# A change to a kernel

A Trainium2 kernel in raw Bass. Each change is traced through the code before it is run; then its result is given, and at the end why.

## The inputs

From the reference program:

~~~python
kernel_name = 'mk_hybrid_d1_jaxref_r8_26ca5f'
~~~

The reference program's inputs, by name, type and shape:

~~~text
L0_attn_a_x: float32 [16, 256, 128]
L0_attn_a_log_A_real: float32 [128, 64]
L0_attn_a_A_imag: float32 [128, 64]
L0_attn_a_C_re: float32 [128, 64]
L0_attn_a_C_im: float32 [128, 64]
L0_attn_a_log_dt: float32 [128]
L0_attn_a_D: float32 [128]
L0_attn_a_ln_w: float32 [128]
L0_attn_a_ln_b: float32 [128]
L0_attn_b_Wqkv: float32 [128, 384]
L0_attn_b_Wout: float32 [128, 128]
L0_ffn_gate_w: float32 [128, 8]
L0_ffn_gate_b: float32 [8]
L0_ffn_w1: float32 [8, 128, 512]
L0_ffn_b1: float32 [8, 512]
L0_ffn_w2: float32 [8, 512, 128]
L0_ffn_b2: float32 [8, 128]
L0_ffn_ws1: float32 [128, 512]
L0_ffn_bs1: float32 [512]
L0_ffn_ws2: float32 [512, 128]
L0_ffn_bs2: float32 [128]
~~~

## The kernel

This version passes the check below. Parts that the changes do not touch are left out, as marked.

~~~python
from contextlib import ExitStack
import numpy as np
import concourse.bass as bass
from concourse import mybir
ALU = mybir.AluOpType
ACT = mybir.ActivationFunctionType
AX = mybir.AxisListType
F32 = mybir.dt.float32
F16 = mybir.dt.float16
BF16 = mybir.dt.bfloat16
I32 = mybir.dt.int32
P = 128
D = 128
NB, SEQ = 16, 256
NT = NB * SEQ // P
TPB = SEQ // P
BANK = 512
# ... lines 18 to 28 left out
NE, HID = 8, 512
NX = NE + 1
MT = HID // P
GT = BANK // P
NG = NT // GT
WS = 1024.0
UN = 8
TS = 2 * P
# ... lines 37 to 39 left out
GRP = 8
NGRP = NT // GRP
ROUTED_IN_ATTENTION = NGRP - 1
STRIDE = NT * P + TS
# ... lines 44 to 46 left out
GH, HG = 4, 4
# ... lines 48 to 51 left out
CT = 8
# ... lines 53 to 88 left out
def front_stage(nc, t):
    with ExitStack() as ctx:
        sem = stage_semaphores(nc, ctx, "c_")
        scratch = t.arena
        at = [0]
        def carve(*shape):
            n = int(np.prod(shape))
            v = scratch[:, at[0]:at[0] + n]
            at[0] += n
            if len(shape) == 2:
                v = v.rearrange("p (a b) -> p a b", b=shape[1])
            if len(shape) == 3:
                v = v.rearrange("p (a b c) -> p a b c", b=shape[1], c=shape[2])
            return v
# ... lines 103 to 130 left out
        ps = t.psum
# ... lines 132 to 158 left out
        up_mm, hidden, split, down_mm, merged, high, primed = (sem(n) for n in (
            "up_mm", "hidden", "split", "down_mm", "merged", "high", "primed"))
# ... lines 161 to 165 left out
        route = route_program(nc, t, sem, scratch[:, early_at + rows_words:])
# ... lines 167 to 175 left out
        def _(sp):
# ... lines 177 to 206 left out
            for r in regs:
                row = sp.snap(r, min_val=0, max_val=NE * STRIDE - TS)
# ... lines 209 to 214 left out
        def _(pool):
# ... lines 216 to 298 left out
        def _(act):
# ... lines 300 to 330 left out
            def normalise(g):
                act.wait_ge(x_nmr, g + 1)
                for i in range(GRP * g, GRP * g + GRP):
                    ins = nc.scalar.activation(XN[:, i, :], t.RES[:, i, :], ACT.Identity,
                                               bias=m_n.nmr[:, i:i + 1], scale=m_n.rstd[:, i:i + 1])
                ins.then_inc(xn_ready, 1)
# ... lines 337 to 347 left out
            def normal(g):
# ... lines 349 to 355 left out
                nc.scalar.activation(t.ROWS[:, s, 0:D], XN[:, s, :], ACT.Copy).then_inc(row_high, 1)
            def gelu(g):
                act.wait_ge(split, g + 1)
# ... lines 359 to 363 left out
                nc.scalar.activation(H16[:, g % 2, 0], HF[:, g % 2], ACT.Copy).then_inc(high, 1)
# ... lines 365 to 368 left out
            for q in range(4):
                act.wait_ge(kdig_mm, q + 1)
                nc.scalar.activation(KDIG[0:LF, :, 32 * q:32 * q + 32],
                                     ps[4 + q][0:LF, :].rearrange("a (h b) -> a b h", b=LF),
                                     ACT.Copy, scale=2.0).then_inc(kdig_sb, 1)
            normalise(1)
            act.wait_ge(klag_mm, 1)
            nc.scalar.activation(KLAG, ps[5][:, 0:SEQ].rearrange("p (t h) -> p t h", h=D), ACT.Copy).then_inc(klag_sb, 1)
# ... lines 377 to 383 left out
            for k in range(2):
                act.wait_ge(halves_mm, k + 1)
                nc.scalar.activation(t.XT[:, k, 0:GRP * P], ps[k].bitcast(F16), ACT.Copy).then_inc(halves, 1)
# ... lines 387 to 400 left out
        def _(pe):
# ... lines 402 to 427 left out
            def down(g):
                pe.wait_ge(split, g + 3)
                pe.wait_ge(merged, g + 1)
                for j in range(GT):
                    out = ps[4 + g % 2][:, D * j:D * j + D]
                    for m in range(MT):
                        js = slice(P * j, P * j + P)
# ... lines 435 to 439 left out
            def gate(g):
                if g == 0:
                    pe.wait_ge(halves, 2)
                else:
                    pe.wait_ge(turned[g], 16 * GRP)
                    route.logits_taken(pe, g - 1)
                    route.ranks_taken(pe, g - 1)
                route.gate(pe, g, ps[7])
# ... lines 448 to 504 left out
        def _(dve):
# ... lines 506 to 600 left out
            dve.sem_inc(split, 2)
# ... lines 602 to 633 left out
            def statistics(g):
                for tt in range(TPB):
                    dve.wait_ge(inv_mm, 2 * g + tt + 1)
                    for b in range(CB):
                        ins = dve.bn_stats(t.STATS[:, 4 * tt + b, :], CONV[2 * g + tt][:, D * b:D * b + D])
                link(ins)
                mg = rows_of(t.NRM, NT + 8 * g, NT + 8 * g + 8)
                norm_statistics(dve, link, t.STATS[:, 0:8, :], mg).then_inc(r_var, 1)
            def offsets(g):
                mg = rows_of(t.NRM, NT + 8 * g, NT + 8 * g + 8)
                dve.wait_ge(r_rstd, g + 1)
                stt(mg.nmr, mg.mean, -1.0, mg.rstd, ALU.mult, ALU.mult).then_inc(r_nmr, 1)
# ... lines 646 to 681 left out
            def split_step(g):
                dve.wait_ge(down_mm, g + 1)
                dve.wait_ge(high, g + 1)
                tt_(H16[:, g % 2, 1], HF[:, g % 2], H16[:, g % 2, 0], ALU.subtract).then_inc(split, 1)
# ... lines 686 to 744 left out
def tile_list(t, dve, link, E8, LISTS, ends_set, listed):
# ... lines 746 to 750 left out
    last = t.BASE[0:1, NGRP, :]
    link(tt(COUNT, last, t.BASE[0:1, 0, :], ALU.subtract))
    dve.tensor_copy(t.ENDS, last).then_inc(ends_set, 1)
# ... lines 754 to 772 left out
def route_program(nc, t, sem, scratch):
# ... lines 774 to 797 left out
    def gate(pe, g, bank):
        for j in range(GRP):
            s = slice(P * (GRP * g + j), P * (GRP * g + j + 1))
            for k, (x, w) in enumerate(((t.XTH, t.GWH), (t.XTL, t.GWH), (t.XTH, t.GWL))):
                ins = pe.matmul(bank[:, NE * j:NE * j + NE], x[:, s], w, start=(k == 0), stop=(k == 2))
        ins.then_inc(gate_mm, 1)
    def logits_taken(pe, g):
        pe.wait_ge(logits_read, g - part.first + 1)
    def rank(pe, g, bank):
        pe.wait_ge(zeroed, 1)
        pe.wait_ge(chosen_set, g - part.first + 1)
        pe.matmul(bank[:, 0:n + NE], t.BEFORE, CHOSEN.rearrange("p t e -> p (t e)"), start=True, stop=False, skip_group_check=True)
        for j in range(GRP):
            ins = pe.matmul(bank[:, NE * (j + 1):n + NE], t.ONES16,
                            CHOSEN[:, j:j + 1, :].broadcast_to([P, GRP - j, NE]),
                            start=False, stop=(j == GRP - 1), skip_group_check=True)
        ins.then_inc(rank_mm, 1)
# ... lines 815 to 830 left out
    def second(dve, g):
# ... lines 832 to 840 left out
    def positions(dve, g, bank):
# ... lines 842 to 845 left out
        dve.tensor_tensor(t.BASE[:, g + 1, :], bank[:, n:n + NE], base, ALU.add).then_inc(ranks_read, 1)
# ... lines 847 to 851 left out
    def dispatch_first(pool, g, tiles=range(GRP)):
        done = g - part.first
        pool.wait_ge(placed, done + 1)
        pool.wait_ge(iotas, 1 + 2 * done)
        for i in range(GRP * g + tiles.start, GRP * g + tiles.stop):
            nc.gpsimd.indirect_dma_start(xs, bass.IndirectOffsetOnAxis(ap=t.PLACE[:, 0, i:i + 1], axis=0),
                                         ROWI[:, i, :], None).then_inc(sent[i % GRP // (GRP // 2)], 16)
    def dispatch_second(pool, g, halves=range(2)):
# ... lines 860 to 872 left out
    def sent_all(pool, last):
        for h in range(2):
            pool.wait_ge(sent[h], 16 * GRP * (last - part.first))
    part.first = 0
    part.clear, part.gate, part.logits_taken, part.rank, part.ranks_taken = clear, gate, logits_taken, rank, ranks_taken
    part.largest, part.second, part.chosen = largest, second, chosen
    part.logits, part.select, part.positions, part.place = logits, select, positions, place
    part.dispatch, part.sent_all = dispatch, sent_all
    part.dispatch_first, part.dispatch_second = dispatch_first, dispatch_second
    return part
def batch_norm_program(nc, t, sem, route, first):
# ... lines 884 to 917 left out
    def turn(sp, c):
        sp.wait_ge(rows_set, c - first + 1)
        if c - first >= 4:
            landed(sp, c - 4)
        for i in range(TPB * c, TPB * c + TPB):
            sp.dma_start_transpose(t.XT[:, :, P * i:P * i + P], t.ROWS[:, i, 0:2 * D]).then_inc(turned[(c - first) % 4], 16)
    def landed(eng, c):
        eng.wait_ge(turned[(c - first) % 4], 16 * TPB * ((c - first) // 4 + 1))
    part.gpsimd, part.scalar, part.turn, part.landed = gpsimd, scalar, turn, landed
    return part
def shared_stage(nc, t, tag, first):
    with ExitStack() as ctx:
        sem = stage_semaphores(nc, ctx, f"x{tag}_")
        up_mm, hidden, split, down_mm, merged, high, primed = (sem(n) for n in (
# ... lines 932 to 940 left out
        at = t.arena[:, 4 * MT * BANK:]
# ... lines 942 to 944 left out
        route = route_program(nc, t, sem, at[:, 6 * NE + SLOTS * (NE + 2):])
        route.first = first
# ... lines 947 to 951 left out
        def _(sp):
# ... lines 953 to 959 left out
            for r in regs:
                row = sp.snap(r, min_val=0, max_val=NE * STRIDE - TS)
# ... lines 962 to 966 left out
        def _(pool):
# ... lines 968 to 977 left out
        def _(pe):
# ... lines 979 to 985 left out
            def down(g):
                pe.wait_ge(split, g + 3)
                pe.wait_ge(merged, g + 1)
                for j in range(GT):
                    out = t.psum[4 + g % 2][:, D * j:D * j + D]
                    for m in range(MT):
                        js = slice(P * j, P * j + P)
# ... lines 993 to 1001 left out
            def gate(g):
                pe.wait_ge(turned[g - first], 16 * len(fresh[g - first]))
                if g > first:
                    route.logits_taken(pe, g - 1)
                route.gate(pe, g, t.psum[6])
            def rank(g):
                if g > first:
                    route.ranks_taken(pe, g - 1)
                route.rank(pe, g, t.psum[7])
# ... lines 1011 to 1018 left out
        def _(act):
            def normal(f, tiles):
# ... lines 1021 to 1027 left out
                nc.scalar.activation(t.ROWS[:, s, 0:D], t.XN[:, s, :], ACT.Copy).then_inc(row_high, 1)
# ... lines 1029 to 1033 left out
            for g in range(NG):
                act.wait_ge(split, g + 1)
# ... lines 1036 to 1040 left out
        def _(dve):
# ... lines 1042 to 1047 left out
            dve.sem_inc(split, 2)
# ... lines 1049 to 1064 left out
            def split_step(g):
# ... lines 1066 to 1069 left out
                dve.tensor_tensor(H16[:, g % 2, 1], HF[:, g % 2], H16[:, g % 2, 0], ALU.subtract).then_inc(split, 1)
# ... lines 1071 to 1093 left out
def routed_program(nc, t, tag, sem, back_at):
    part = Bag()
    at = [0]
# ... lines 1097 to 1114 left out
    at[0] = back_at if back_at is not None else at[0]
    BACK = [carve(F32, 2, CT, D) for _ in range(NT // CT)]
# ... lines 1117 to 1120 left out
    up_mm, hidden, high, split, down_mm, y_set = (sem(n) for n in (
        "up_mm", "hidden", "high", "split", "down_mm", "y_set"))
    back_in, primed = [sem(f"back_in{i}") for i in range(NT // CT)], sem("primed")
    ps = t.psum
# ... lines 1125 to 1127 left out
    def after(eng, s, n):
        if not (isinstance(n, int) and n <= 0):
            eng.wait_ge(s, n)
# ... lines 1131 to 1145 left out
        tiles = xs.bitcast(F16)[:, 0:2 * D].rearrange("(s p) r -> s p r", p=TS)
# ... lines 1147 to 1172 left out
    def tensor(pe):
# ... lines 1174 to 1195 left out
        def body(k, first, last):
            mine = expert_values(pe, k, 0)
            late = expert_values(pe, k, 1)
# ... lines 1199 to 1220 left out
    def vector(dve):
        def take_out(k, i, e):
            n = k * UN + i
            after(dve, down_mm, n + 1)
            after(dve, y_out[i % 4], written(k, i) - 16 * NHALF)
            dve.tensor_tensor(Y[i % 4], ps[6 + i % 2][:, 0:NHALF * D].rearrange("p (h d) -> p h d", d=D),
                              t.B2[:, e, :].rearrange("p (o d) -> p o d", o=1).broadcast_to([P, NHALF, D]), ALU.add).then_inc(y_set, 1)
        def fetch_bias(i, e):
            dve.tensor_copy(BIAS[i % 4], t.B1[:, e, :]).then_inc(bias_set, 1)
        def body(k, first, last):
            ahead = expert_values(dve, k, 2)
            late = expert_values(dve, k, 1)
# ... lines 1233 to 1237 left out
            for i in range(tiles_of(last)):
# ... lines 1239 to 1243 left out
                dve.tensor_tensor(H16[i % 4][:, 1], HF[i % 2], H16[i % 4][:, 0], ALU.subtract).then_inc(split, 1)
# ... lines 1245 to 1264 left out
        ins = dve.scalar_tensor_tensor(res, routed.BACK[c][:, 0, i % CT], t.WEIGHT[:, 0, i:i + 1], res, ALU.mult, ALU.add)
    return ins
def weigh_second(nc, t, routed, c, tiles):
    for i in tiles:
        row = routed.BACK[c][:, 1, i % CT]
        ins = nc.scalar.activation(row, row, ACT.Copy, scale=t.WEIGHT[:, 1, i:i + 1])
    return ins
def last_stage(nc, t, store):
    with ExitStack() as ctx:
# ... lines 1274 to 1280 left out
        def _(sp):
# ... lines 1282 to 1287 left out
        def _(pool):
            routed.gpsimd(pool)
        @block.tensor
        def _(pe):
            routed.tensor(pe)
        @block.scalar
        def _(act):
# ... lines 1295 to 1300 left out
        def _(dve):
# ... lines 1302 to 1311 left out
def middle_program(nc, t, sem, routed):
    first_added, second_weighted, summed = sem("d_first_added"), sem("d_second_weighted"), sem("d_summed")
    link_step, stats_in, rooted, nmr = sem("d_link"), sem("d_stats"), sem("d_rooted"), sem("d_nmr")
    xn_act, xn_dve, turned, high, low = sem("d_xn_act"), sem("d_xn_dve"), sem("d_turned"), sem("d_high"), sem("d_low")
    part = Bag()
    part.low = low
# ... lines 1318 to 1326 left out
    def second(k):
# ... lines 1328 to 1335 left out
    def weigh(act, k):
        act.wait_ge(routed.back_in[chunk(k)], 32)
        weigh_second(nc, t, routed, chunk(k), tiles(k)).then_inc(second_weighted, 1)
    def first(dve, k):
        dve.wait_ge(routed.back_in[chunk(k)], 32)
        weigh_first(dve, t, routed, chunk(k), tiles(k)).then_inc(first_added, 1)
    def add(dve, k):
        dve.wait_ge(first_added, k + 1)
        dve.wait_ge(second_weighted, k + 1)
        dve.tensor_tensor(t.RES[:, rows(k), :], t.RES[:, rows(k), :], second(k), ALU.add).then_inc(summed, 1)
    def statistics(dve, k):
        dve.wait_ge(summed, k + 1)
        for i in tiles(k):
            ins = dve.bn_stats(t.RSTATS[:, i, :], t.RES[:, i, :])
        link_dve(dve, ins)
        norm_statistics(dve, lambda x: link_dve(dve, x), t.RSTATS[:, rows(k), :], numbers(k)).then_inc(stats_in, 1)
# ... lines 1352 to 1355 left out
    def offsets(dve, k):
        m = numbers(k)
        dve.wait_ge(rooted, k + 1)
        dve.scalar_tensor_tensor(m.nmr, m.mean, -1.0, m.rstd, ALU.mult, ALU.mult).then_inc(nmr, 1)
    def normal_dve(dve, k):
        m, first = numbers(k), PIECES[k][0]
# ... lines 1362 to 1367 left out
        m, first = numbers(k), PIECES[k][0]
# ... lines 1369 to 1373 left out
    def bank(q):
        return t.psum[4 + q] if q < 4 else t.psum[1]
    def turn(pe, q):
# ... lines 1377 to 1380 left out
        if q > 4:
            pe.wait_ge(low, q)
# ... lines 1383 to 1385 left out
    def highs(act, q):
        act.wait_ge(turned, q + 1)
        nc.scalar.activation(t.XTH[:, BANK * q:BANK * (q + 1)], bank(q), ACT.Copy).then_inc(high, 1)
    def lows(dve, q):
        dve.wait_ge(high, q + 1)
        s = slice(BANK * q, BANK * (q + 1))
        dve.tensor_tensor(t.XTL[:, s], bank(q), t.XTH[:, s], ALU.subtract).then_inc(low, 1)
    part.weigh, part.first, part.add, part.statistics, part.root = weigh, first, add, statistics, root
    part.offsets, part.normal_dve, part.normal = offsets, normal_dve, normal
    part.turn, part.highs, part.lows = turn, highs, lows
    return part
def attention_stage(nc, t):
    with ExitStack() as ctx:
        sem = stage_semaphores(nc, ctx, "a_")
        routed = routed_program(nc, t, "f", sem, ARENA - BACK_WORDS)
        middle = middle_program(nc, t, sem, routed)
        at = [0]
# ... lines 1403 to 1412 left out
        KST = [carve(F16, HG, SEQ) for _ in range(3)]
        DENSE = [carve(F16, 4, SEQ) for _ in range(2)]
        PR = [carve(F32, 3, BANK) for _ in range(2)]
# ... lines 1416 to 1427 stand in the diff
        XH = t.XTH.rearrange("p (b n) -> p b n", n=SEQ)
# ... lines 1429 to 1434 stand in the diff
            "proj", "v_mm", "highs_set", "parts", "vset", "m_mm", "m_red", "m16", "mt_mm", "mrow_set"))
        dense_out, qk_in = [sem(f"dense_out{i}") for i in range(2)], [sem(f"qk_in{i}") for i in range(3)]
        mrow_in = [sem(f"mrow_in{h}") for h in range(2)]
        (st_mm, exps, av_mm, ot_set, ft_mm, att, fa_mm, att_hi, att_lo, fo_mm, added) = (sem(n) for n in (
            "st_mm", "exps", "av_mm", "ot_set", "ft_mm", "att", "fa_mm", "att_hi", "att_lo", "fo_mm", "added"))
        block = ctx.enter_context(nc.Block())
        def after(eng, s, n):
            if not (isinstance(n, int) and n <= 0):
                eng.wait_ge(s, n)
        assert at[0] + ROUTE_WORDS <= ARENA - BACK_WORDS
# ... lines 1445 to 1456 stand in the diff
        def _(sp):
            for r in range(3):
                sp.dma_start(t.dram["spread"][r][:, 3], t.dram["fixed_rows"]).then_inc(consts_in, 16)
            routed.sync(sp)
            sp.wait_ge(consts_in, 48)
            sp.wait_ge(cleared, 8)
            def load_qk(c):
# ... lines 1464 to 1486 stand in the diff
                    load_qk(b + 2)
            body(-2, 0, STAGES[-2])
            pipeline(sp, body)
            for c in range(NB - 5, NB - 1):
                batches.landed(sp, c)
        @block.gpsimd
        def _(pool):
            words = [v.rearrange("p G g n -> p (G g n)").bitcast(F32) for v in QPAD]
            for v in (*words, V32[0], V32[1], IDB, MASKB, MASKT):
# ... lines 1496 to 1501 left out
            nc.gpsimd.affine_select(out=MASKB, in_=MASKB, compare_op=ALU.is_ge, fill=-1.0e30, base=0,
                                    pattern=[[0, GH], [-1, P]], channel_multiplier=1).then_inc(masks, 1)
            nc.gpsimd.affine_select(out=MASKT, in_=MASKT, compare_op=ALU.is_ge, fill=-1.0e30, base=0,
                                    pattern=[[0, GH], [1, P]], channel_multiplier=-1).then_inc(masks, 1)
            routed.gpsimd(pool)
            for k in range(len(PIECES)):
                middle.root(pool, k)
            route.clear(pool)
# ... lines 1510 to 1519 stand in the diff
            def project(c):
                if c < TPB:
                    pe.wait_ge(middle.low, 1)
                for k in range(2):
                    out, ws = ps[0][:, SEQ * k:SEQ * k + SEQ], slice(D * k, D * k + D)
                    for i, (w, x) in enumerate(((t.QKWH, XH), (t.QKWH, XL), (t.QKWL, XH))):
                        ins = pe.matmul(out, w[:, ws], x[:, c, :], start=(i == 0), stop=(i == 2))
                ins.then_inc(proj, 1)
            def values(c):
                for tile in range(TPB):
                    js = slice(P * tile, P * tile + P)
# ... lines 1531 to 1563 stand in the diff
                    after(pe, mrow_in[G // 2], 64 * b + 64)
                if b == 0 and G == 0:
                    pe.wait_ge(middle.low, 4)
                after(pe, exps, 4 * b + G)
# ... lines 1568 to 1577 stand in the diff
                    after(pe, vset, b + 1)
                if G % 2 == 0:
                    after(pe, ot_set, 2 * b - 1 + G // 2)
                half = ps[4][:, SEQ * (G % 2):SEQ * (G % 2) + SEQ]
                for g in range(GH):
                    out = half[32 * g:32 * g + 32, :]
                    early = PR[G % 2][:, g // 2, SEQ * (g % 2):SEQ * (g % 2) + SEQ]
                    late = PR[G % 2][:, 2, P * g:P * g + P]
                    pe.matmul(out, V32[q][:, 0, 4 * G + g, :], early, start=True, stop=False)
                    ins = pe.matmul(out[:, P:2 * P], V32[q][:, 1, 4 * G + g, :], late, start=False, stop=True)
                ins.then_inc(av_mm, 1)
            def turn_back(b, q, tile):
# ... lines 1590 to 1595 stand in the diff
                    ins = pe.transpose(ps[1][:, P * G:P * G + P], OT[q][:, G, P * tile:P * tile + P], t.ID)
                ins.then_inc(ft_mm, 1)
            def turn_out(b):
                after(pe, att, 2 * b + 2)
                for tile in range(TPB):
                    ins = pe.transpose(ps[1][:, P * tile:P * tile + P], ATT[:, tile, :], t.ID)
                ins.then_inc(fa_mm, 1)
            def project_out(b):
                after(pe, att_lo, b + 1)
                for tile in range(TPB):
                    js, out = slice(P * tile, P * tile + P), slice(SEQ + P * tile, SEQ + P * tile + P)
                    for i, (x, w) in enumerate(((ATH, t.VOWH), (ATL, t.VOWH), (ATH, t.VOWL))):
# ... lines 1608 to 1614 stand in the diff
                    if G == 0 and second:
                        if first:
                            after(pe, parts, b + 2)
                        if gate_group(b - 1) is not None:
                            route.logits_taken(pe, gate_group(b - 1))
                        if rank_group(b - 1) is not None:
                            route.ranks_taken(pe, rank_group(b - 1))
# ... lines 1622 to 1654 stand in the diff
                        after(pe, mrow_set, 2 * b + 3)
                        route.gate(pe, gate_group(b), ps[0])
# ... lines 1657 to 1669 stand in the diff
            middle.turn(pe, 1)
            pe.wait_ge(cast, 1)
            pipeline(pe, body)
        @block.scalar
        def _(act):
# ... lines 1675 to 1684 left out
            def highs(c):
                after(act, proj, c + 1)
                if c >= 2:
                    act.wait_ge(dense_out[c % 2], 48 * (c // 2))
                nc.scalar.activation(DENSE[c % 2][:, 1:3], ps[0].rearrange("p (k n) -> p k n", n=SEQ), ACT.Copy).then_inc(highs_set, 1)
            def store_qk(c):
                to = t.dram["spread"][c % 3].rearrange("k c d g G n -> c (d g G) k n")
                words = DENSE[c % 2].rearrange("p k n -> p (k n)").bitcast(F32).rearrange("p (k n) -> p k n", k=4)
                if c >= 3:
                    act.wait_ge(qk_in[c % 3], 80 * (c // 3))
                act.wait_ge(parts, c + 1)
                act.dma_start(to[0], words[:, 1:3]).then_inc(dense_out[c % 2], 16)
                act.dma_start(to[1], words[:, 1:4:2]).then_inc(dense_out[c % 2], 16)
                act.dma_start(to[2], words[:, 0:3:2]).then_inc(dense_out[c % 2], 16)
            def values(c, r):
                after(act, v_mm, c + 1)
                nc.scalar.activation(V32[r][:, :, :, 0:8], ps[1][:, 0:SEQ].rearrange("p (t h d) -> p t h d", t=TPB, d=8),
                                     ACT.Copy).then_inc(vset, 1)
# ... lines 1703 to 1709 stand in the diff
                nc.scalar.activation(PR[G % 2], t.psum_all[:, 5:8, :], ACT.Exp, scale=1.0 / LOGIT).then_inc(exps, 1)
            def take_out(b, q, half):
                after(act, av_mm, 4 * b + 2 * half + 2)
                nc.scalar.activation(OT[q][:, 2 * half:2 * half + 2, :], ps[4].rearrange("p (g n) -> p g n", n=SEQ),
                                     ACT.Copy).then_inc(ot_set, 1)
            def out_high(b):
# ... lines 1716 to 1722 stand in the diff
                    if G == 2 and first:
# ... lines 1724 to 1750 stand in the diff
            middle.weigh(act, 3)
            middle.weigh(act, 4)
# ... lines 1753 to 1755 left out
        def _(dve):
# ... lines 1757 to 1764 left out
            middle.statistics(dve, 1)
            middle.lows(dve, 0)
            middle.first(dve, 2)
            tt, ts, stt = dve.tensor_tensor, dve.tensor_scalar, dve.scalar_tensor_tensor
            def split(c):
# ... lines 1770 to 1789 stand in the diff
            def normalise(b, tile):
                after(dve, ft_mm, 2 * b + tile + 1)
                src = ps[1].rearrange("p (h d) -> p h d", d=32)
                dve.reciprocal(RC[:, tile, :], src[:, :, 8]).then_inc(rc_set, 1)
                dve.wait_ge(rc_set, 2 * b + tile + 1)
                tt(ATT[:, tile, :].rearrange("p (h d) -> p h d", d=8), src[:, :, 0:8],
                   RC[:, tile, :].rearrange("p (h o) -> p h o", o=1).broadcast_to([P, NH, 8]), ALU.mult).then_inc(att, 1)
            def statistics(b):
                after(dve, added, b + 1)
                for tile in range(TPB):
                    ins = dve.bn_stats(t.RSTATS[:, TPB * b + tile, :], t.RES[:, TPB * b + tile, :])
                ins.then_inc(row_stats, 1)
            def out_low(b):
                after(dve, att_hi, b + 1)
                tt(ATL, ps[1][:, 0:SEQ], ATH, ALU.subtract).then_inc(att_lo, 1)
            def add(b):
# ... lines 1806 to 1821 stand in the diff
                        route.largest(dve, rank_group(b))
                    if G == 1 and rank_group(b) is not None:
                        route.second(dve, rank_group(b))
                    if G == 2 and rank_group(b) is not None:
                        route.chosen(dve, rank_group(b))
                    if G == HG - 1 and rank_group(b) is not None:
                        route.positions(dve, rank_group(b), ps[0])
                    if G == 0 and rank_group(b - 1) is not None:
# ... lines 1830 to 1855 stand in the diff
            middle.statistics(dve, 2)
            middle.lows(dve, 1)
            middle.first(dve, 3)
            middle.offsets(dve, 2)
            middle.add(dve, 3)
            pipeline(dve, body)
def host_tables():
# ... lines 1863 to 1881 left out
    c["rank"] = np.tile(np.arange(NE, 0, -1.0), (P, 1))
# ... lines 1883 to 1896 left out
def build(nc, dram):
    with ExitStack() as ctx:
        t = Bag()
        t.dram = dram
        def sb(name, shape, dt=F32):
            return ctx.enter_context(nc.sbuf_tensor(name, shape, dt))
# ... lines 1903 to 1909 left out
        t.psum_all = ctx.enter_context(nc.psum_tensor("banks", [P, 8, BANK], F32))[:]
# ... lines 1911 to 1921 left out
        t.ID16, t.ONES16, t.BEFORE = sb("ID16", [P, P], F16)[:], sb("ONES16", [P, P], F16)[:], sb("BEFORE", [P, P], F16)[:]
# ... lines 1923 to 1967 left out
~~~

## The check

Each version is built for the chip and then run in the instruction-level simulator with its race detector on. The run must end, and the outputs must be finite and agree with the reference within bounds. A version can fail by a data race, a semaphore race, a deadlock, NaN or inf, wrong values, a read of memory that it has not written, or a refusal by the build. The simulator fills memory that was never written with NaN and refuses most reads of bytes that still belong to an earlier tile.

## Change 1, to the kernel above

~~~diff
--- before.py
+++ after.py
@@ -1416,12 +1416,12 @@
         OT = [carve(F32, HG, SEQ) for _ in range(2)]
         ATT = carve(F32, TPB, D)
         ATH, ATL = carve(F16, SEQ), carve(F16, SEQ)
-        MX = carve(F32, 2, TPB, GH, 2)
-        M16 = carve(F16, 2, TPB, GH, 2, 2)
-        MROW = [carve(F16, SEQ) for _ in range(2)]
+        MX = carve(F32, 2, TPB, 2, GH)
+        M16 = carve(F16, 2, TPB, 2, GH, 2)
+        MROW = [carve(F16, 2, SEQ) for _ in range(2)]
         RC = carve(F32, TPB, NH)
         at[0] = max(at[0], routed.words)
-        QPAD = [carve(F16, HG, GH, SEQ) for _ in range(3)]
+        QPAD = [carve(F16, 2, HG, SEQ) for _ in range(3)]
         V32 = [carve(F32, TPB, NH, 32) for _ in range(2)]
         IDB, MASKB, MASKT = carve(BF16, P), carve(BF16, GH, P), carve(BF16, GH, P)
         ID16 = t.ID16
@@ -1429,6 +1429,10 @@
         XL = t.XTL.rearrange("p (b n) -> p b n", n=SEQ)
         RESB = t.RES.rearrange("p (b t) d -> p b (t d)", t=TPB)
         ps = t.psum
+        HALF = P // 2
+        PAIR = [slice(HALF * a, HALF * a + HALF) for a in range(2)]
+        SPAN = P // GH
+        MAX_ROW = 26
         (consts_in, cleared, masks, cast, m_high, rc_set) = (sem(n) for n in (
             "consts_in", "cleared", "masks", "cast", "m_high", "rc_set"))
         (proj, v_mm, highs_set, parts, vset, m_mm, m_red, m16, mt_mm, mrow_set) = (sem(n) for n in (
@@ -1445,12 +1449,12 @@
         route = route_program(nc, t, sem, t.arena[:, at[0]:])
         batches = batch_norm_program(nc, t, sem, route, 0)
         row_stats, turned_batch = sem("row_stats"), sem("turned_batch")
-        STAGES = {b: (0 <= b < NB, -1 <= b < NB - 1, b < NB - 2, 1 <= b) for b in range(-2, NB + 1)}
+        STAGES = {b: (0 <= b < NB, -1 <= b < NB - 1, b < NB - 2, 1 <= b <= NB, 2 <= b) for b in range(-2, NB + 2)}
         def pipeline(eng, body):
-            for b in range(-1, NB + 1):
+            for b in range(-1, NB + 2):
                 body(b, b % 2, STAGES[b])
         def gate_group(b):
-            return (b - 5) // 4 if b >= 5 and (b - 5) % 4 == 0 and (b - 5) // 4 < ROUTED_IN_ATTENTION else None
+            return (b - 6) // 4 if b >= 6 and (b - 6) % 4 == 0 and (b - 6) // 4 < ROUTED_IN_ATTENTION else None
         def rank_group(b):
             return gate_group(b - 1)
         @block.sync
@@ -1464,23 +1468,23 @@
                 sp.wait_ge(dense_out[c % 2], 48 * (c // 2 + 1))
                 after(sp, st_mm, 4 * (c - 2))
                 q, k = (t.dram["spread"][c % 3][i] for i in range(2))
-                sp.dma_start(KST[c % 3].bitcast(F32), k.rearrange("c d g G n -> (c d g) G n")).then_inc(qk_in[c % 3], 16)
+                sp.dma_start(KST[c % 3].bitcast(F32).rearrange("p G n -> p (G n)"),
+                             k.rearrange("c d g G n -> g (c d) (G n)")).then_inc(qk_in[c % 3], 16)
                 q = q.rearrange("c d g G n -> g (c d) G n")
                 for g in range(GH):
-                    sp.dma_start(QPAD[c % 3][g:P:GH, :, g, :].bitcast(F32), q[g]).then_inc(qk_in[c % 3], 16)
+                    sp.dma_start(QPAD[c % 3][SPAN * g:SPAN * g + SPAN, g % 2, :, :].bitcast(F32), q[g]).then_inc(qk_in[c % 3], 16)
             def spread_m(c, r, h):
                 after(sp, mrow_set, 2 * c + h + 1)
                 for g in range(GH):
-                    row = GH * 26 + g
-                    sp.dma_start(QPAD[c % 3][row:row + GH + 1:GH, 2 * h:2 * h + 2, g, :],
-                                 MROW[h][4 * g:4 * g + 4, :]).then_inc(mrow_in[h], 16)
+                    row = SPAN * g + MAX_ROW
+                    sp.dma_start(QPAD[c % 3][row:row + 2, g % 2, 2 * h:2 * h + 2, :],
+                                 MROW[h][2 * g:2 * g + 2]).then_inc(mrow_in[h], 16)
             def body(b, q, stages):
-                second, first, projections, output = stages
+                second, first, projections, output, last = stages
                 if second:
                     spread_m(b, q, 1)
-                if 2 <= b <= NB:
-                    sp.wait_ge(v_mm, b - 1)
-                    batches.turn(sp, b - 2)
+                if 3 <= b <= NB + 1:
+                    batches.turn(sp, b - 3)
                 if first:
                     spread_m(b + 1, 1 - q, 0)
                 if projections:
@@ -1510,10 +1514,11 @@
             for c in range(NB - 1):
                 pool.wait_ge(row_stats, c + 1)
                 batches.gpsimd(pool, c)
-                if c >= 5 and (c - 5) % 4 == 0:
-                    route.dispatch_first(pool, (c - 5) // 4)
                 if c >= 6 and (c - 6) % 4 == 0:
-                    route.dispatch_second(pool, (c - 6) // 4)
+                    route.dispatch_first(pool, (c - 6) // 4)
+                if c >= 7 and (c - 7) % 4 == 0:
+                    route.dispatch_second(pool, (c - 7) // 4)
+            route.dispatch_second(pool, ROUTED_IN_ATTENTION - 1)
             route.sent_all(pool, ROUTED_IN_ATTENTION)
         @block.tensor
         def _(pe):
@@ -1531,33 +1536,26 @@
                     for i, (x, w) in enumerate(((XH, t.VOWH), (XL, t.VOWH), (XH, t.VOWL))):
                         ins = pe.matmul(ps[1][:, js], x[:, c, js], w[:, 0:D], start=(i == 0), stop=(i == 2))
                 ins.then_inc(v_mm, 1)
-            def maxima(c, r, G, blocks):
-                if G == 0 and 0 in blocks:
+            def maxima(c, G, tile):
+                first = 1 - tile
+                if G == 0 and first == 0:
                     after(pe, qk_in[c % 3], 80 * (c // 3 + 1))
-                for k in blocks:
-                    n = 3 * G + k
-                    bank = ps[2 + n % 2]
-                    after(pe, m_red, 12 * c + n - 1)
-                    if k == 0:
-                        pe.matmul(bank, IDB, MASKB.rearrange("p g n -> p (g n)"), start=True, stop=False)
-                        for g in range(GH):
-                            ins = pe.matmul(bank[:, P * g:P * g + P], QPAD[c % 3][:, G, g, 0:P], KST[c % 3][:, G, 0:P],
-                                            start=False, stop=(g == GH - 1))
-                    else:
-                        out = bank.rearrange("p (h t n) -> p h t n", t=TPB, n=P)
-                        pe.matmul(out[:, :, 1, :], IDB, MASKB[:, 0:2, :], start=True, stop=False, skip_group_check=True)
-                        for h in range(2):
-                            g = 2 * (k - 1) + h
-                            for tile in range(TPB):
-                                ins = pe.matmul(out[:, h, tile, :], QPAD[c % 3][:, G, g, P:2 * P],
-                                                KST[c % 3][:, G, P * tile:P * tile + P], start=False,
-                                                stop=(h == 1 and tile == 1), skip_group_check=True)
-                    ins.then_inc(m_mm, 1)
+                after(pe, m_red, 8 * c + 2 * G + first)
+                keys, queries = P * tile + P, slice(P * tile, P * tile + P)
+                for a in range(2):
+                    out = ps[2 + a][:, 0:2 * keys].rearrange("p (s n) -> p s n", n=keys)[:, :, P * tile:P * tile + P]
+                    pe.matmul(out, IDB, MASKB[:, 0:2, :], start=True, stop=False, skip_group_check=True)
+                for s in range(2):
+                    for a in range(2):
+                        ins = pe.matmul(ps[2 + a][:, keys * s:keys * s + keys], QPAD[c % 3][PAIR[a], s, G, queries],
+                                        KST[c % 3][PAIR[a], G, 0:keys], start=False, stop=(s == 1), skip_group_check=True)
+                ins.then_inc(m_mm, 1)
             def turn_maxima(c, h):
                 after(pe, m16, 2 * c + h + 1)
-                for tile in range(TPB):
-                    ins = pe.transpose(ps[0].bitcast(F16)[0:16, P * tile:P * tile + P],
-                                       M16[:, h, tile].rearrange("p g c h -> p (g c h)"), ID16)
+                for i in range(2):
+                    for tile in range(TPB):
+                        ins = pe.transpose(ps[0].bitcast(F16)[0:8, SEQ * i + P * tile:SEQ * i + P * tile + P],
+                                           M16[:, h, tile, i].rearrange("p g c -> p (g c)"), ID16)
                 ins.then_inc(mt_mm, 1)
             def scores(b, q, G):
                 if G % 2 == 0:
@@ -1568,10 +1566,17 @@
                 for a in range(2):
                     out = ps[5 + a].rearrange("p (h t n) -> p h t n", t=TPB, n=P)
                     pe.matmul(out[:, :, 0, :], IDB, MASKT[:, 0:2, :], start=True, stop=False, skip_group_check=True)
-                    pe.matmul(ps[5 + a], KST[b % 3][:, G, 0:P], QPAD[b % 3][:, G, 2 * a:2 * a + 2, :], start=False, stop=True,
-                              skip_group_check=True)
-                pe.matmul(ps[7], IDB, MASKT.rearrange("p g n -> p (g n)"), start=True, stop=False)
-                pe.matmul(ps[7], KST[b % 3][:, G, P:2 * P], QPAD[b % 3][:, G, :, P:2 * P], start=False, stop=True).then_inc(st_mm, 1)
+                pe.matmul(ps[7], IDB, MASKT.rearrange("p g n -> p (g n)"), start=True, stop=False, skip_group_check=True)
+                def early(a):
+                    return pe.matmul(ps[5 + a], KST[b % 3][PAIR[a], G, 0:P], QPAD[b % 3][PAIR[a], :, G, :], start=False,
+                                     stop=True, skip_group_check=True)
+                def late(a):
+                    return pe.matmul(ps[7][:, SEQ * a:SEQ * a + SEQ], KST[b % 3][PAIR[a], G, P:2 * P],
+                                     QPAD[b % 3][PAIR[a], :, G, P:2 * P], start=False, stop=True, skip_group_check=True)
+                early(0)
+                late(1)
+                early(1)
+                late(0).then_inc(st_mm, 1)
             def weigh(b, q, G):
                 after(pe, exps, 4 * b + G + 1)
                 if G == 0:
@@ -1590,6 +1595,7 @@
                 if tile == 0:
                     after(pe, ot_set, 2 * b + 2)
                     after(pe, added, b)
+                    after(pe, vset, min(b + 3, NB))
                 else:
                     after(pe, att, 2 * b + 1)
                 for G in range(HG):
@@ -1608,7 +1614,7 @@
                         ins = pe.matmul(ps[1][:, out], x[:, js], w[:, D:2 * D], start=(i == 0), stop=(i == 2))
                 ins.then_inc(fo_mm, 1)
             def body(b, q, stages):
-                second, first, projections, output = stages
+                second, first, projections, output, last = stages
                 for G in range(HG):
                     if second:
                         scores(b, q, G)
@@ -1622,33 +1628,35 @@
                         after(pe, mrow_set, 2 * b + 1)
                         turn_maxima(b, 1)
                     if G == 2 and first:
+                        after(pe, mrow_set, 2 * b + 2)
                         if projections:
                             after(pe, parts, b + 3)
                         turn_maxima(b + 1, 0)
-                    if isinstance(b, int) and b == -1 and G == 0:
+                    if G == 0 and output:
+                        weigh(b - 1, 1 - q, HG - 1)
+                    if G >= 1 and second:
+                        weigh(b, q, G - 1)
+                    if b == -1 and G == 0:
                         pe.wait_ge(masks, 5)
                     if first:
-                        maxima(b + 1, 1 - q, G, (0, 1))
-                    if projections and G == 0:
+                        maxima(b + 1, G, 1)
+                    if projections and G == 1:
                         after(pe, mrow_set, 2 * b + 2)
                         after(pe, parts, b + 2)
                         project(b + 2)
-                    if first:
-                        maxima(b + 1, 1 - q, G, (2,))
-                    if b == -1 and G == 0:
-                        middle.turn(pe, 2)
-                        middle.turn(pe, 3)
+                    if G == 0 and last:
+                        project_out(b - 2)
+                    if b == 1 and G == 0:
+                        middle.turn(pe, NG - 1)
+                        pe.wait_ge(middle.low, NG)
+                    if G == 0 and first:
+                        after(pe, att_lo, b - 1)
+                        values(b + 1)
                     if output:
-                        if G == 0 and second:
-                            after(pe, vset, b + 1)
-                        if G < TPB:
-                            turn_back(b - 1, 1 - q, G)
-                        elif G == 2:
+                        if 1 <= G <= TPB:
+                            turn_back(b - 1, 1 - q, G - 1)
+                        elif G == 3:
                             turn_out(b - 1)
-                        else:
-                            project_out(b - 1)
-                    if second:
-                        weigh(b, q, G)
                     if G == HG - 1 and gate_group(b) is not None:
                         for c in range(4 * gate_group(b), 4 * gate_group(b) + 4):
                             batches.landed(pe, c)
@@ -1657,13 +1665,15 @@
                     if G == HG - 1 and rank_group(b) is not None:
                         after(pe, mrow_set, 2 * b + 3)
                         route.rank(pe, rank_group(b), ps[0])
-                    if b == 0:
-                        middle.turn(pe, 4 + G)
-                    if first and G == HG - 1:
-                        after(pe, added, b)
-                        if b == 0:
-                            pe.wait_ge(middle.low, NG)
-                        values(b + 1)
+                    if first:
+                        maxima(b + 1, G, 0)
+                    if b == -1 and G == 0:
+                        middle.turn(pe, 2)
+                        middle.turn(pe, 3)
+                    if b == 0 and G >= 1:
+                        if G == 1:
+                            pe.wait_ge(vset, 2)
+                        middle.turn(pe, 3 + G)
             routed.tensor(pe)
             middle.turn(pe, 0)
             body(-2, 0, STAGES[-2])
@@ -1703,7 +1713,8 @@
             def maxima_rows(c, h):
                 after(act, mt_mm, 2 * c + h + 1)
                 after(act, mrow_in[h], 64 * c)
-                nc.scalar.activation(MROW[h][0:16, :], ps[0].bitcast(F16)[0:16, 0:SEQ], ACT.Copy).then_inc(mrow_set, 1)
+                nc.scalar.activation(MROW[h][0:8], ps[0].bitcast(F16)[0:8, 0:2 * SEQ].rearrange("p (h n) -> p h n", n=SEQ),
+                                     ACT.Copy).then_inc(mrow_set, 1)
             def expo(b, G):
                 after(act, st_mm, 4 * b + G + 1)
                 after(act, av_mm, 4 * b + G - 1)
@@ -1716,7 +1727,7 @@
                 after(act, fa_mm, b + 1)
                 nc.scalar.activation(ATH, ps[1][:, 0:SEQ], ACT.Copy).then_inc(att_hi, 1)
             def body(b, q, stages):
-                second, first, projections, output = stages
+                second, first, projections, output, last = stages
                 for G in range(HG):
                     if G == 0 and second:
                         maxima_rows(b, 1)
@@ -1724,27 +1735,30 @@
                         maxima_rows(b + 1, 0)
                     if second:
                         expo(b, G)
-                    if projections and G == 0:
+                    if output and G == 0:
+                        take_out(b - 1, 1 - q, 1)
+                    if second and G == 2:
+                        take_out(b, q, 0)
+                    if b == 1 and G == 0:
+                        middle.highs(act, NG - 1)
+                    if first and G == 0:
+                        values(b + 1, 1 - q)
+                    if projections and G == 1:
                         highs(b + 2)
-                    if 2 <= b <= NB and G == 1:
+                        store_qk(b + 2)
+                    if output and G == 3:
+                        out_high(b - 1)
+                    if 2 <= b <= NB and G == 3:
                         batches.scalar(act, b - 2)
-                    if projections and G == 1:
-                        store_qk(b + 2)
-                    if output and G == 2:
-                        out_high(b - 1)
-                    if second and G % 2 == 1:
-                        take_out(b, q, G // 2)
                     if b == -1 and G == 0:
                         middle.highs(act, 2)
                         middle.highs(act, 3)
                     if b == -1 and G == 3:
                         middle.normal(act, 3)
-                    if b == 0:
-                        middle.highs(act, 4 + G)
+                    if b == 0 and G >= 1:
+                        middle.highs(act, 3 + G)
                     if b == 0 and G == 1:
                         middle.normal(act, 4)
-                if first:
-                    values(b + 1, 1 - q)
             body(-2, 0, STAGES[-2])
             middle.normal(act, 1)
             middle.highs(act, 1)
@@ -1770,20 +1784,21 @@
                 after(dve, highs_set, c + 1)
                 tt(DENSE[c % 2][:, 0:4:3], ps[0].rearrange("p (k n) -> p k n", n=SEQ), DENSE[c % 2][:, 1:3],
                    ALU.subtract).then_inc(parts, 1)
-            def reduce(c, G):
-                for k in range(3):
-                    n = 3 * G + k
-                    after(dve, m_mm, 12 * c + n + 1)
-                    if k == 0:
-                        out, src = MX[:, G // 2, 0, :, G % 2], ps[2 + n % 2].rearrange("p (g n) -> p g n", n=P)
-                    else:
-                        out, src = MX[:, G // 2, 1, 2 * (k - 1):2 * k, G % 2], ps[2 + n % 2].rearrange("p (g n) -> p g n", n=SEQ)
-                    dve.tensor_reduce(out, src, AX.X, ALU.max).then_inc(m_red, 1)
+            def reduce(c, G, between=lambda: None):
+                for tile in (1, 0):
+                    first = 1 - tile
+                    after(dve, m_mm, 8 * c + 2 * G + first + 1)
+                    keys = P * tile + P
+                    src = t.psum_all[:, 2:4, 0:2 * keys].rearrange("p a (s n) -> p a s n", n=keys)
+                    dve.tensor_reduce(MX[:, G // 2, tile, G % 2, :].rearrange("p (a s) -> p a s", s=2), src, AX.X,
+                                      ALU.max).then_inc(m_red, 1)
+                    if tile == 1:
+                        between()
             def split_maxima(c, h):
-                after(dve, m_red, 12 * c + 6 * h + 6)
+                after(dve, m_red, 8 * c + 4 * h + 4)
                 after(dve, mt_mm, 2 * c + h - 1)
-                mx = MX[:, h].rearrange("p t g h -> p (t g) h")
-                hi_m, lo_m = (M16[:, h, :, :, i, :].rearrange("p t g h -> p (t g) h") for i in range(2))
+                mx = MX[:, h].rearrange("p t h g -> p (t h g)")
+                hi_m, lo_m = (M16[:, h, :, :, :, i].rearrange("p t h g -> p (t h g)") for i in range(2))
                 ts(hi_m, mx, -1.0 / 1024, None, ALU.mult).then_inc(m_high, 1)
                 after(dve, m_high, 2 * c + h + 1)
                 stt(lo_m, mx, -1.0 / 1024, hi_m, ALU.mult, ALU.subtract).then_inc(m16, 1)
@@ -1806,16 +1821,29 @@
                 after(dve, fo_mm, b + 1)
                 stt(RESB[:, b, :], ps[1][:, SEQ:2 * SEQ], 1.0 / (WQ * WQ), RESB[:, b, :], ALU.mult, ALU.add).then_inc(added, 1)
             def body(b, q, stages):
-                second, first, projections, output = stages
+                second, first, projections, output, last = stages
+                def between(G):
+                    if G == 0 and last:
+                        add(b - 2)
+                        if b <= NB:
+                            statistics(b - 2)
+                    if output and 1 <= G <= TPB:
+                        normalise(b - 1, G - 1)
+                    if b == -1 and G == 2:
+                        middle.offsets(dve, 3)
+                        middle.first(dve, 4)
+                        middle.add(dve, 4)
+                    if b == 0 and G == 0:
+                        middle.statistics(dve, 4)
+                    if b == 0 and G == 1:
+                        middle.offsets(dve, 4)
+                    if b == 1 and G == 0:
+                        middle.lows(dve, NG - 1)
                 for G in range(HG):
                     if first:
-                        reduce(b + 1, G)
-                    if output and G == HG - 1:
-                        add(b - 1)
-                    if projections and G == 0:
-                        split(b + 2)
-                    if output and G == HG - 1:
-                        statistics(b - 1)
+                        reduce(b + 1, G, lambda: between(G))
+                    else:
+                        between(G)
                     if G == HG - 1 and gate_group(b) is not None:
                         route.logits(dve, gate_group(b), ps[0])
                     if G == 0 and rank_group(b) is not None:
@@ -1830,26 +1858,17 @@
                         route.place(dve, rank_group(b - 1))
                     if first and G % 2 == 1:
                         split_maxima(b + 1, G // 2)
-                    if output:
-                        if G < TPB:
-                            normalise(b - 1, G)
-                        elif G == 2:
-                            out_low(b - 1)
+                    if projections and G == 1:
+                        split(b + 2)
+                    if output and G == 3:
+                        out_low(b - 1)
                     if b == -1 and G == 0:
                         middle.statistics(dve, 3)
                     if b == -1 and G == 1:
                         middle.lows(dve, 2)
                         middle.lows(dve, 3)
-                    if b == -1 and G == 2:
-                        middle.offsets(dve, 3)
-                        middle.first(dve, 4)
-                        middle.add(dve, 4)
-                    if b == 0 and G == 0:
-                        middle.statistics(dve, 4)
-                    if b == 0 and G == 1:
-                        middle.offsets(dve, 4)
-                    if b == 0:
-                        middle.lows(dve, 4 + G)
+                    if b == 0 and G >= 1:
+                        middle.lows(dve, 3 + G)
             body(-2, 0, STAGES[-2])
             middle.normal_dve(dve, 1)
             middle.add(dve, 2)
~~~

### Trace

1. Diff in order.
 - MX, M16, MROW and QPAD change layout; PAIR, SPAN and MAX_ROW are new.
 - STAGES gains a `last` flag and trip NB+1; the gate trips move by one.
 - `load_qk` and `spread_m` address partitions as 32g + row.
 - Pool dispatch is later by one.
 - `maxima` uses banks 2 and 3 together, with `m_red` and `m_mm` now 8 per c.
 - `turn_maxima` writes 8 partitions of bank 0.
 - `scores` splits into 64-row matmuls on banks 5 to 7.
 - `turn_back` gains a `vset` wait.
 - The PE body moves `weigh`, `project_out` and `values`.
 - ACT's `maxima_rows` changes shape, and its body moves `take_out`, `values`, `highs` and `out_high`.
 - DVE's `reduce`, `split_maxima` and body order change.

2. Layout. Partition 32g+row sits in pair a=g//2 with s=g%2. `QPAD[..][SPAN*g:SPAN*g+SPAN, g % 2, :, :]` fills [32,4,256] halves, and the other s block stays zero from the clear. K arrives as `g (c d) (G n)`, the same row order. Its destination is [128, X] against [4,32,X]; the passing MROW copy already paired [2,2,256] with [4,256], so equal element counts suffice there. The layout agrees.

3. Maxima rows. `M16[:, h, tile, i]` gives column 2g+c, so the transpose fills partitions 0:8 and columns 256i+128tile. `MROW[h][2*g:2*g+2]` is [2,2,256], and its destination is rows 32g+26 and 32g+27 with G 2h..2h+1. The fp16 transpose output covers 512 of bank 0's 1024 half-words. The values match.

4. Counts. For c=0, G=0, tile 1 the PE waits m_red>=0 and increments m_mm to 1; DVE waits 1 and sets m_red to 1; tile 0 waits 1. For c=15, G=3, tile 0 the PE waits 127 and DVE waits 128. `split_maxima(c,0)` waits 8c+4, after G=1. Banks 2 and 3 are therefore never written before their last reduction. For tile 1, mask `start=True` clears each bank's bits, then columns 0:128 of each s are overwritten and the masked ones accumulate, as the Trainium skill's PSUM page states.

5. Could the two row tiles in bank 7 collide? The order is early(0), late(1), early(1), late(0). early(1) uses late(1)'s rows and separates it from late(0). The skill says that matmuls start and complete in program order, but also warns about different row tiles in one bank. early(1), occupying the same rows as late(1), keeps late(0) from starting until late(1) has streamed. No fault is established here.

6. Bank 0. `project(b+2)` at G=1 waits `mrow_set` 2b+2 and `parts` b+2. `turn_maxima(b+1,0)` at G=2 waits `mrow_set` 2b+2 and `parts` b+3, which DVE's split at G=1 supplies. No cycle appears: ACT's `highs` at G=1 follows expo(b,1), whose av_mm>=4b comes from weigh(b-1,3) at PE G=0.

7. Bank 4. `take_out(b,q,half)` reads all of `ps[4]` and makes ot_set 2b+half+1. The unchanged guard in `weigh` is `after(pe, ot_set, 2 * b - 1 + G // 2)` for even G: weigh(b,2) waits only ot_set>=2b, while take_out(b,0) makes 2b+1. weigh(b,0) waits 2b-1, while take_out(b-1,1) makes 2b. What supplied the missing increment before?

8. Old ACT order: expo(b,1), take_out(b,0), expo(b,2). `weigh` also waits `exps` 4b+G+1, so expo(b,2) complete implied that take_out(b,0), ahead of it in ACT's strict FIFO, was done. Likewise take_out(b-1,1) preceded expo(b,0).

9. New ACT order, body b:
 - G=0: expo(b,0), then `take_out(b - 1, 1 - q, 1)`.
 - G=2: expo(b,2), then `take_out(b, q, 0)`.
 Both reads now come after the exp whose increment `weigh` waits for.

10. Run b=0.
 - PE at G=2 does weigh(0,1), giving av_mm=2.
 - ACT finishes expo(0,2), exps=3, then starts take_out(0,0) once av_mm>=2, reading bank 4.
 - PE at G=3 does scores(0,3), waiting exps>=3. It then does `weigh(b, q, G - 1)` with G-1=2, waiting exps>=3 and ot_set>=0, which is skipped.
 - It writes `ps[4][:, 0:256]` with start=True while ot_set may still be 0.

11. Does another PE wait close it? At G=2 after weigh(0,1), the PE waits m_red for maxima, a DVE semaphore; for b>=1 it also waits `att`, from normalise. At G=3 the scores wait names expo(b,2), not expo(b,3). The `m16` wait of turn_maxima is DVE's too. `mrow_set` 2b+2 precedes expo(b,0). None requires take_out(b,0). Nor does the new `vset` wait, whose ACT copy comes at G=0.

12. Middle trip b=5: weigh(5,2) waits ot_set>=10 and exps>=23; take_out(5,0) makes 11. weigh(5,0) at G=1 waits ot_set>=9 and exps>=21; take_out(4,1) makes 10 and follows expo(5,0). turn_back(4,0) waits 10, but the PE issues it after weigh(5,0). Last trip b=15: weigh(15,2) waits 30, and take_out(15,0) makes 31. The gap is in every trip.

13. Bank 1. At G=0 the PE does project_out(b-2), then values(b+1) after only att_lo>=b-1. DVE `add(b-2)` reads `ps[1][:, 256:512]` from fo_mm onward, while values writes `ps[1][:, 0:256]`. The old `after(pe, added, b)` before values was removed. From b=2 the same bank and quadrants can be touched by the PE and DVE at once, which the PSUM page calls a collision even on disjoint columns.

14. Weighing. The bank 4 overwrite has real byte overlap, is unordered on every trip, and is met first at b=0. Both instructions are released by the end of expo(b,2). The bank 1 conflict follows from b=2. Layouts, counts and progress hold. The forecast is a data race on `ps[4]` between `weigh(b,2)` and `take_out(b,0)`.

Verdict before the run: it fails with a data race (chance of passing: 5 in 100).

### Result

The version failed with a data race.

~~~text
PsumBankConflict: PSUM bank conflict (core 0): PE WRITE(banks) and the earlier PE WRITE(banks) both use PSUM bank 7, partitions 0-31, and nothing orders them: the earlier instruction is PE instruction #2341 and engine PE is only synchronized with PE instructions through #2330. PSUM collision: two Tensor Engine matmuls from different row tiles (stationary operands at SBUF partitions 64 and 0, tiling mode 64x128) write the same PSUM bank quadrant (partitions 0-127 and 0-127) without ordering. The PE array runs different row tiles of one tiling mode concurrently; on trn2 this is NRT error 1004 (PSUM_COLLISION) at 4 or more fp32 columns per matmul and silently wrong sums at 1-2 columns.
Prior Instruction I-8641 :  PE Matmult out=[dt.float32@banks_set+3840:[[4096, 128], [1, 256]]] in=[dt.float16@ARENA_set+3557600:[[55296, 64], [1024, 2], [1, 128]], dt.float16@ARENA_set+3539072:[[55296, 64], [1, 128]]] start_tensor_calc=False stop_tensor_calc=True tile_size=(64, 128) tile_position=(64, 0) 
Current Instruction I-8643 :  PE Matmult out=[dt.float32@banks_set+3584:[[4096, 128], [1, 256]]] in=[dt.float16@ARENA_set+18656:[[55296, 64], [1024, 2], [1, 128]], dt.float16@ARENA_set+128:[[55296, 64], [1, 128]]] start_tensor_calc=False stop_tensor_calc=True tile_size=(64, 128) tile_position=(0, 0)  update:S[a_st_mm]++1
~~~

## Trying a fix

The message names two TensorE writes to bank 7: I-8641, rows 64, columns 256:512, is late(1); I-8643, rows 0, columns 0:256, incrementing st_mm, is late(0). The change split scores into 64-row tiles. Only early(1), on bank 6, stands between them; queue order does not order row tiles on one bank, so step 5's argument fails. The three banks hold four pieces, so two must share. late(0) needs a wait on late(1)'s completion: one increment per scores call, hence 4 * b + G + 1. In maxima each pair keeps its own bank. Two unordered bank uses from the same change are mended too: bank 4 (steps 9 and 10), where take_out(b-1,1) and take_out(b,0) make ot_set 2b and 2b+1, and bank 1 (step 13), where values must wait for add(b-2), making added b-1.

~~~diff
--- before.py
+++ after.py
@@ -1450,4 +1450,5 @@
         batches = batch_norm_program(nc, t, sem, route, 0)
         row_stats, turned_batch = sem("row_stats"), sem("turned_batch")
+        late_mm = sem("late_mm")
         STAGES = {b: (0 <= b < NB, -1 <= b < NB - 1, b < NB - 2, 1 <= b <= NB, 2 <= b) for b in range(-2, NB + 2)}
         def pipeline(eng, body):
@@ -1575,6 +1576,7 @@
                                      QPAD[b % 3][PAIR[a], :, G, P:2 * P], start=False, stop=True, skip_group_check=True)
                 early(0)
-                late(1)
+                late(1).then_inc(late_mm, 1)
                 early(1)
+                pe.wait_ge(late_mm, 4 * b + G + 1)
                 late(0).then_inc(st_mm, 1)
             def weigh(b, q, G):
@@ -1583,5 +1585,5 @@
                     after(pe, vset, b + 1)
                 if G % 2 == 0:
-                    after(pe, ot_set, 2 * b - 1 + G // 2)
+                    after(pe, ot_set, 2 * b + G // 2)
                 half = ps[4][:, SEQ * (G % 2):SEQ * (G % 2) + SEQ]
                 for g in range(GH):
@@ -1651,5 +1653,5 @@
                         pe.wait_ge(middle.low, NG)
                     if G == 0 and first:
-                        after(pe, att_lo, b - 1)
+                        after(pe, added, b - 1)
                         values(b + 1)
                     if output:
~~~

late(0) now starts after late(1) completes. The two stricter waits can be met: weigh(b-1,3) and weigh(b,1) are issued before the weigh calls that need their take_out, and DVE reaches add(b-2) from the tile-1 maxima and project_out(b-2), both issued before values. The late_mm target is reached within each call. The att_lo wait dropped before values is repeated inside project_out. Remaining risks are one more semaphore and another hidden fault in left-out helpers; a pass is likelier than not. Chance of passing: 77 in 100.

The patched version deadlocked.

~~~text
DeadlockException: Deadlock detected!
simulate(): machine quiescent with 33 timeline(s) still parked — deadlock:
  core 0 I-11607: parked on SemWait { wait: SyncWait { sync_type: semaphore, id: 162, ant_name: Some("a_mrow_set"), wait_mode: sem_ge_imm, wait_value: Some(33), wait_reg: None }, receive_overhead_ns: 12 }
  core 0 I-12594: parked on SemWait { wait: SyncWait { sync_type: semaphore, id: 172, ant_name: Some("a_av_mm"), wait_mode: sem_ge_imm, wait_value: Some(64), wait_reg: None }, receive_overhead_ns: 8 }
  core 0 I-12596: parked on DeviceAcquire { device: Engine { engine: Activation, component: WAIT_STAGE }, role: OTHER, parts: DeviceParts { mask: 65535, mode: 0 } }
  core 0 I-12598: parked on DeviceAcquire { device: Engine { engine: Activation, component: WAIT_STAGE }, role: OTHER, parts: DeviceParts { mask: 65535, mode: 0 } }
[cut]
~~~

### A second try, on top of the first

The first try's faults are gone; the hang is another one they hid. PE instruction I-11607 waits a_mrow_set for 33, but maxima_rows runs twice for each of 16 batches, 32 in all. The change moved gate_group to trips 6, 10 and 14, so rank_group falls on 7, 11 and 15; after(pe, mrow_set, 2 * b + 3) asks 33 at b=15, where before its last trip 14 asked 31. ACT's I-12594, wanting av_mm 64, waits on weigh(15,3), behind it in PE's queue; the list is cut. At b=15 the last bank 0 reader before the rank is maxima_rows(15,1), making 32, so the target is capped there. The same tail skips statistics(15), which the passing kernel ran; left-out shared_stage code likely reads those RSTATS rows, so it is restored.

~~~diff
--- before.py
+++ after.py
@@ -1666,5 +1666,5 @@
                         route.gate(pe, gate_group(b), ps[0])
                     if G == HG - 1 and rank_group(b) is not None:
-                        after(pe, mrow_set, 2 * b + 3)
+                        after(pe, mrow_set, min(2 * b + 3, 2 * NB))
                         route.rank(pe, rank_group(b), ps[0])
                     if first:
@@ -1828,6 +1828,5 @@
                     if G == 0 and last:
                         add(b - 2)
-                        if b <= NB:
-                            statistics(b - 2)
+                        statistics(b - 2)
                     if output and 1 <= G <= TPB:
                         normalise(b - 1, G - 1)
~~~

The capped wait is met by maxima_rows(15,1) early in trip 15, so PE goes on to weigh(15,3), av_mm reaches 64 and the tail drains. Trips 7 and 11 keep 17 and 25, and the gate's last target is 31. statistics(15) waits for added 16, which add(15) supplies just before it. What remains is the unrun end of the stage and its hand-over to left-out code, where one more fault could show. Chance of passing: 80 in 100.

The patched version passed the check.

The check passed; the patched version was not run on a chip. The `late_mm` wait cures the bank 7 conflict, and the cap cures the deadlock, since no 33rd increment exists. The new waits bar the overlap of the two late halves, of `weigh` with `take_out`, and of `values` with `add`; `statistics(15)` is no longer skipped. Restoring that call guesses at left-out lines, and no run shows it was needed. No run tested the bank 4 and bank 1 hunks alone.

## Why change 1 failed

The rule comes from the Trainium skill's PSUM page: matmuls from different row tiles of one tiling mode may not write one bank and quadrant at the same time, and software must order them. Before the change each of these matmuls used all 128 rows, so there was one row tile. Error 1004 is reported on trn2 for unordered row tiles. No run on a chip shows whether the intervening `early(1)` would keep these two apart.

The second rule: a wait target may not exceed the increments the program makes. Before the change, the target of the last rank trip, 31, stayed below the total, 32.

The trace in hindsight. The outcome, a failure, was reached by a wrong cause: step 14 forecast `ps[4]`, while the message names bank 7. Step 5 had the right pair and closed it.

Step 5 closes the pair wrongly. It rests on "keeps late(0) from starting until late(1) has streamed", but `early(1)` gives no completion wait, and the check counts the pair as unordered. In trip b=0, `scores` at G=0 comes before `weigh(0,2)` at G=3, so bank 7 is met first.

Step 14 is also false in "counts and progress hold". Step 1 notes that "the gate trips move by one", but no step recounts the `mrow_set` target of the rank trip that moves with them.

The bank 4 and bank 1 faults of steps 10 and 13 recount correctly, and the patched version orders both.

To carry over. When a full-height matmul is split into row halves that write one PSUM bank and quadrant, check for a wait on the first half's completion before the second; a matmul between them, or disjoint columns, is not such a wait. When a step moves to a later trip, recount its wait targets at its last trip against the total of increments.
